# A change to a kernel

A Trainium2 kernel in raw Bass for eight cores. Each change is traced through the code before it is run; then its result is given, and at the end why.

## The inputs

From the reference program:

~~~python
kernel_name = 'mk_prb_d1_jaxref_1024_ba21f0'
def setup_inputs(seed: int = 0):
    np.random.seed(seed)
    _w = jnp.asarray
    def _L0_attn_setup():
        import jax, jax.numpy as jnp
        import numpy as np
        D_MODEL = 1024
        N_HEADS = 16
        HEAD_DIM = D_MODEL // N_HEADS
        ROPE_BASE = 10000.0
        def _rope_tables(T, dtype=jnp.float32):
            half = HEAD_DIM // 2
            inv_freq = 1.0 / ROPE_BASE ** (jnp.arange(0, HEAD_DIM, 2, dtype=jnp.float32) / HEAD_DIM)
            t = jnp.arange(T, dtype=jnp.float32)
            freqs = jnp.einsum('i,j->ij', t, inv_freq)
            return (jnp.cos(freqs).astype(dtype), jnp.sin(freqs).astype(dtype))
        def _apply_rotary(x, cos, sin):
            B, T, H, D = x.shape
            xr = x.reshape(B, T, H, D // 2, 2)
            x0, x1 = (xr[..., 0], xr[..., 1])
            c = cos[None, :, None, :]
            s = sin[None, :, None, :]
            out = jnp.stack([x0 * c - x1 * s, x0 * s + x1 * c], axis=-1)
            return out.reshape(B, T, H, D)
        key = jax.random.key(seed)
        ks = jax.random.split(key, 5)
        x = jax.random.normal(ks[0], (4, 1024, D_MODEL), dtype=jnp.float32)
        init = 1.0 / np.sqrt(D_MODEL)
        Wq = jax.random.uniform(ks[1], (D_MODEL, D_MODEL), jnp.float32, -init, init)
        Wk = jax.random.uniform(ks[2], (D_MODEL, D_MODEL), jnp.float32, -init, init)
        Wv = jax.random.uniform(ks[3], (D_MODEL, D_MODEL), jnp.float32, -init, init)
        Wo = jax.random.uniform(ks[4], (D_MODEL, D_MODEL), jnp.float32, -init, init)
        return {'x': x, 'Wq': Wq, 'Wk': Wk, 'Wv': Wv, 'Wo': Wo}
    _L0_attn_in = _L0_attn_setup()
    def _L0_ffn_setup():
        import jax, jax.numpy as jnp
        import numpy as np
        EMB_DIM = 1024
        HIDDEN = int(2 / 3 * 4 * EMB_DIM)
        NUM_EXPERTS = 8
        TOP_K = 2
        B, S = (4, 1024)
        key = jax.random.key(seed)
        ks = jax.random.split(key, 5)
        sc = 1.0 / np.sqrt(EMB_DIM)
        sh = 1.0 / np.sqrt(HIDDEN)
        return {'x': jax.random.normal(ks[0], (B, S, EMB_DIM), dtype=jnp.float32), 'Wg': jax.random.normal(ks[1], (NUM_EXPERTS, EMB_DIM), dtype=jnp.float32) * sc, 'W1': jax.random.normal(ks[2], (NUM_EXPERTS, HIDDEN, EMB_DIM), dtype=jnp.float32) * sc, 'W2': jax.random.normal(ks[3], (NUM_EXPERTS, HIDDEN, EMB_DIM), dtype=jnp.float32) * sc, 'W3': jax.random.normal(ks[4], (NUM_EXPERTS, EMB_DIM, HIDDEN), dtype=jnp.float32) * sh}
    _L0_ffn_in = _L0_ffn_setup()
    _d = {
        "L0_attn_x": _L0_attn_in["x"],
        "L0_attn_Wq": _L0_attn_in["Wq"],
        "L0_attn_Wk": _L0_attn_in["Wk"],
        "L0_attn_Wv": _L0_attn_in["Wv"],
        "L0_attn_Wo": _L0_attn_in["Wo"],
        "L0_ffn_Wg": _L0_ffn_in["Wg"],
        "L0_ffn_W1": _L0_ffn_in["W1"],
        "L0_ffn_W2": _L0_ffn_in["W2"],
        "L0_ffn_W3": _L0_ffn_in["W3"],
    }
    _x0 = _d["L0_attn_x"]
    _d["L0_attn_x"] = jax.random.normal(jax.random.fold_in(jax.random.key(seed), 1), (8, 2048, 1024), dtype=_x0.dtype)
    del _x0
    return _d
~~~

## The kernel

This version passes the check below. Parts that the changes do not touch are left out, as marked.

~~~python
import contextlib
import numpy as np
import concourse.bacc as bacc
import concourse.bass as bass
import concourse.mybir as mybir
from concourse.bass_utils import run_bass_kernel_spmd
F32 = mybir.dt.float32
BF16 = mybir.dt.bfloat16
I32 = mybir.dt.int32
AF = mybir.ActivationFunctionType
ALU = mybir.AluOpType
AX = mybir.AxisListType
T = 2048
D = 1024
KC = 8
NB = 16
NT = 4
NHP = 8
E = 8
HCH = 22
EPS = 1e-5
SCALE = 0.125
NBLK = 39
SLOTS = NBLK * 128
NPAIR = 20
NGRP = 5
HG = ((0, 6), (6, 12), (12, 17), (17, 22))
NQUAD = 10
AO = 0
QHS = 16384
KHS = 18432
VH = (20480, 22528)
PRB = (24576, 33792)
ATT = 26624
WQB, WQSB, WKB, WKSB = 28672, 29696, 30720, 31744
WVB = 32768
POOLB_N = 35840
RT1, RT2 = 0, 512
DIAG = 2048
A_XN = 0
A_PB = 32768
A_ARF = 104448
A_CSB = 113920
A_XG = 122112
A_XNF = 122112
A_XNR = 130304
A_RT = 163072
A_TMP = 201984
A_KEEP = 210176
A_END = 212800
A_XW = 65536
A_RES = 73728
A_SIL = 65536
A_HID = 67584
A_HST = 201984
A_W3 = (72960, 0)
A_HQ = 49152
A_RS0 = 67584
A_CMB = 72960
def n_groups(q):
    return (q + 4) // 4
def n_chunks(q):
    return ((q + 1) * 128 + 511) // 512
def quad_blocks(q):
    return range(q * 4, min(q * 4 + 4, NBLK))
GROUPS_HP = sum(2 * n_groups(q) for q in range(NB))
CHUNKS_HP = sum(2 * n_chunks(q) for q in range(NB))
UNITS_HP = 2 * NB
NPAIRS = HCH * NPAIR
NUNIT = 8 * NBLK
def build_nc():
    nc = bacc.Bacc("TRN2", target_bir_lowering=False)
    dt = nc.dram_tensor
    x_in = dt("x", [T, D], F32, kind="ExternalInput").ap()
    wq_l = dt("wq_l", [NHP, 128, 1024], F32, kind="ExternalInput").ap()
    wqs_l = dt("wqs_l", [NHP, 128, 1024], F32, kind="ExternalInput").ap()
    wk_l = dt("wk_l", [NHP, 128, 1024], F32, kind="ExternalInput").ap()
    wks_l = dt("wks_l", [NHP, 128, 1024], F32, kind="ExternalInput").ap()
    wv_r = dt("wv_r", [NHP, 128, 1024], F32, kind="ExternalInput").ap()
    wo_r = dt("wo_r", [NHP, 128, 1024], F32, kind="ExternalInput").ap()
    wg_r = dt("wg_r", [128, 64], F32, kind="ExternalInput").ap()
    w12_l = dt("w12_l", [HCH, KC, 128, 2048], F32, kind="ExternalInput").ap()
    w3_l = dt("w3_l", [2, HCH, 128, 4096], F32, kind="ExternalInput").ap()
    ct_in = dt("ct", [128, T], F32, kind="ExternalInput").ap()
    st_in = dt("st", [128, T], F32, kind="ExternalInput").ap()
    i128_in = dt("i128", [128, 128], F32, kind="ExternalInput").ap()
    trineg_in = dt("trineg", [128, 128], F32, kind="ExternalInput").ap()
    rc_in = dt("rc", [128, 560], F32, kind="ExternalInput").ap()
    out = dt("out", [T, D], F32, kind="ExternalOutput").ap()
    xg = dt("xg", [SLOTS, D], BF16).ap()
    hid_d = dt("hid_d", [HCH, 128, SLOTS], BF16).ap()
    y_d = [dt(f"y_d{h}", [SLOTS, 512], F32).ap() for h in range(2)]
    res_d = dt("res_d", [T, D], F32).ap()
    w3_b = dt("w3_b", [2, HCH, 128, 4096], BF16).ap()
    with contextlib.ExitStack() as ctx:
        en = ctx.enter_context
        base = (nc.sbuf_base + 31) // 32 * 32
        en(nc.sbuf_tensor("arena", [128, A_END], mybir.dt.uint8))
        def at(name, shape, dtype, off):
            return nc.alloc_sbuf_tensor_at(name, shape, dtype, offset=base + off)
        xn = at("xn", [128, KC * T], BF16, A_XN)
# ... lines 102 to 112 left out
        zt = at("zt", [128, D], BF16, A_XNR + 32768 + 12 * 544 + 2240 + 768 + 512)
        xgT = at("xgT", [128, KC * SLOTS], BF16, A_XG)
        i128f = at("i128f", [128, 128], F32, A_TMP)
        trineg = at("trineg_s", [128, 128], F32, A_TMP + 512)
        dgb = at("dgb", [128, 256], BF16, A_TMP + 1024)
        stat = at("stat", [128, 64], F32, A_TMP + 1536)
        wgr = at("wgr", [128, 64], F32, A_TMP + 1792)
        i128b = at("i128b", [128, 128], BF16, A_KEEP)
        gts = at("gts", [128, 64], F32, A_KEEP + 256)
        slots = at("slots", [128, 32], I32, A_KEEP + 512)
        tab = at("tab", [128, 64], I32, A_KEEP + 640)
        wo_off = [A_PB + WQB * 2 + i * 2048 for i in range(5)] + [A_CSB + i * 2048 for i in range(3)]
        wo = [at(f"wo{i}", [128, D], BF16, wo_off[i]) for i in range(NHP)]
        xw = [at(f"xw{i}", [128, D], F32, A_XW + i * 4096) for i in range(2)]
        rs = [at(f"rs{i}", [128, D], F32, A_RES + i * 4096) for i in range(2)]
        w12 = [[at(f"w12_{s}_{k}", [128, 2048], BF16, (s * KC + k) * 4096) for k in range(KC)]
               for s in range(2)]
        sil = [at(f"sil{i}", [128, 256], F32, A_SIL + i * 1024) for i in range(2)]
        hid = [at(f"hid{i}", [128, 256], BF16, A_HID + i * 512) for i in range(4)]
        hst = [at(f"hst{i}", [128, 1024], BF16, A_HST + i * 2048) for i in range(2)]
        w3 = [[at(f"w3_{s}_{c}", [128, 4096], BF16, A_W3[s] + c * 8192) for c in range(6)]
              for s in range(2)]
        hq = [at(f"hq{i}", [128, 6 * 512], BF16, A_HQ + i * 6144) for i in range(3)]
        yac = at("yac", [128, NBLK * 512], F32, A_XG)
        ya = [at(f"ya{i}", [128, 512], F32, A_TMP + i * 2048) for i in range(2)]
        yb = [at(f"yb{i}", [128, 512], F32, A_TMP + 4096 + i * 2048) for i in range(2)]
# ... lines 139 to 142 left out
        pp = en(nc.psum_tensor("pp", [128, 4096], F32))
        def sem(n):
            return en(nc.semaphore(n))
# ... lines 146 to 153 left out
        d_w12 = (sem("d_w120"), sem("d_w121"))
        d_hst = (sem("d_hst0"), sem("d_hst1"))
# ... lines 156 to 167 left out
        v_var, v_rstd, v_xn, v_xnf = sem("v_var"), sem("v_rstd"), sem("v_xn"), sem("v_xnf")
        v_mask, v_dm, v_rt = sem("v_mask"), sem("v_dm"), sem("v_rt")
        a_sd, a_xnr, a_xn, a_e2 = sem("a_sd"), sem("a_xnr"), sem("a_xn"), sem("a_e2")
        p_xt, p_gate, p_rank = sem("p_xt"), sem("p_gate"), sem("p_rank")
        p_qk, p_v, p_sc, p_tr, p_pv, p_wo = (sem("p_qk"), sem("p_v"), sem("p_sc"),
                                             sem("p_tr"), sem("p_pv"), sem("p_wo"))
        v_rope, v_diag, v_dgb, v_cast, v_wo = (sem("v_rope"), sem("v_diag"), sem("v_dgb"),
                                               sem("v_cast"), sem("v_wo"))
        a_v, a_exp, a_ao = sem("a_v"), sem("a_exp"), sem("a_ao")
        p_h, p_tp, a_sil, a_ev, v_hid = sem("p_h"), sem("p_tp"), sem("a_sil"), sem("a_ev"), sem("v_hid")
        p_y, v_y, v_cmb = sem("p_y"), sem("v_y"), sem("v_cmb")
        block = en(nc.Block())
        xn_kt = xn[:].rearrange("p (k t) -> p k t", k=KC)
        xgT_ks = xgT[:].rearrange("p (k t) -> p k t", k=KC)
        yac_jn = yac[:].rearrange("p (j n) -> p j n", j=NBLK)
        gate_ps = pp[:, 3584:3712]
        rank_ps = pp[:, 3840:3976]
        @block.sync
        def _(e):
# ... lines 187 to 199 left out
            e.wait_ge(p_gate, NB)
            e.wait_ge(v_rt, 2)
            for r in range(8):
                e.dma_start_transpose(xgT_ks[:, :, r * 624:(r + 1) * 624],
# ... lines 204 to 211 left out
                    e.dma_start(xw[b % 2][:],
                                x_in[(b + 2) * 128:(b + 3) * 128, :]).then_inc(d_xw[b % 2], 16)
            for c in range(HCH):
                for gi in range(NGRP):
                    g = c * NGRP + gi
                    w = min(1024, SLOTS - gi * 1024)
                    e.wait_ge(a_ev, g + 1)
                    e.dma_start(hid_d[c, :, gi * 1024:gi * 1024 + w],
                                hst[g % 2][:, 0:w]).then_inc(d_hst[g % 2], 16)
                if c == 2:
                    e.wait_ge(d_res[0], 16 * NB // 2)
                    e.wait_ge(d_res[1], 16 * NB // 2)
                    e.wait_ge(d_cv[0], 16 * HG[0][1])
                    for cc in range(HG[0][1]):
                        e.dma_start(w3[0][cc][:], w3_b[0, cc]).then_inc(d_w3[0], 16)
            e.wait_ge(p_h, NPAIRS)
            e.wait_ge(d_hst[0], 16 * HCH * NGRP // 2)
            e.wait_ge(d_hst[1], 16 * HCH * NGRP // 2)
            e.wait_ge(d_xgT, 16 * 8)
            n_quad = 0
            for h in range(2):
                for c0, c1 in HG:
                    for q in range(NQUAD):
                        w = len(quad_blocks(q)) * 128
                        ring = n_quad % 3
                        if n_quad >= 3:
                            po = n_quad - 3
                            e.wait_ge(p_y, (po // NQUAD) * NBLK + min((po % NQUAD) * 4 + 4, NBLK))
                        hv = hq[ring][:].rearrange("p (c t) -> p c t", c=6)
                        e.dma_start(hv[:, 0:c1 - c0, 0:w],
# ... lines 242 to 249 left out
        def _(e):
            e.memset(zt[:], 0.0).then_inc(g_zero, 1)
            e.dma_start(csb[:, 0:T], ct_in).then_inc(c_ct, 16)
            e.dma_start(csb[:, T:2 * T], st_in).then_inc(c_st, 16)
            e.dma_start(i128b[:], i128_in).then_inc(c_i128b, 16)
            for hp in range(NHP):
                if hp == 0:
# ... lines 257 to 268 left out
                if hp == 0:
                    e.wait_ge(v_rt, 1)
                    e.wait_ge(d_zero, 16 * NBLK)
                    for b in range(NB):
                        for k in range(2):
                            e.indirect_dma_start(
                                xg[:, :], bass.IndirectOffsetOnAxis(ap=slots[:, k * NB + b:k * NB + b + 1], axis=0),
                                xnr[:, b * D:(b + 1) * D], None).then_inc(d_scat, 16)
                for m in range(hp * 6, min(hp * 6 + 6, 2 * HCH)):
                    h, c = m // HCH, m % HCH
                    gh = sum(c >= c1 for _, c1 in HG)
                    e.dma_start(w3_b[h, c], w3_l[h, c]).then_inc(d_cv[h * 4 + gh], 16)
            e.wait_ge(p_v, 4 * NHP)
            e.wait_ge(p_qk, 16 * NHP)
            for i in range(5):
                e.dma_start(wo[i][:], wo_r[i]).then_inc(d_wo, 16)
            for k in range(KC):
                e.dma_start(w12[0][k][:], w12_l[0, k]).then_inc(d_w12[0], 16)
            e.wait_ge(v_rope, NHP * NT)
            for i in range(5, NHP):
                e.dma_start(wo[i][:], wo_r[i]).then_inc(d_wo, 16)
            e.wait_ge(p_wo, 2 * NB)
            for c in range(1, HCH):
                if c >= 2:
                    e.wait_ge(p_h, NPAIR * (c - 1))
                for k in range(KC):
                    e.dma_start(w12[c % 2][k][:], w12_l[c, k]).then_inc(d_w12[c % 2], 16)
            e.wait_ge(d_y, 16 * NQUAD)
            e.wait_ge(a_ev, HCH * NGRP)
            for i in range(2):
                e.wait_ge(d_hst[i], 16 * HCH * NGRP // 2)
            for tb in range(NB):
                if tb >= 2:
                    e.wait_ge(d_out[tb % 2], 16 * (tb // 2))
                e.indirect_dma_start(ya[tb % 2][:], None, y_d[0][:, :], bass.IndirectOffsetOnAxis(
                    ap=slots[:, tb:tb + 1], axis=0)).then_inc(d_g[tb % 2], 16)
                e.indirect_dma_start(yb[tb % 2][:], None, y_d[0][:, :], bass.IndirectOffsetOnAxis(
                    ap=slots[:, NB + tb:NB + tb + 1], axis=0)).then_inc(d_g[tb % 2], 16)
            e.wait_ge(p_y, 7 * NBLK)
            e.wait_ge(d_y, 16 * 2 * NQUAD)
            for tb in range(NB):
                if tb >= 8:
                    e.wait_ge(d_out2[tb % 8], 16)
                e.indirect_dma_start(ya2[tb % 8][:], None, y_d[1][:, :], bass.IndirectOffsetOnAxis(
                    ap=slots[:, tb:tb + 1], axis=0)).then_inc(d_g2[tb % 8], 16)
                e.indirect_dma_start(yb2[tb % 8][:], None, y_d[1][:, :], bass.IndirectOffsetOnAxis(
                    ap=slots[:, NB + tb:NB + tb + 1], axis=0)).then_inc(d_g2[tb % 8], 16)
        @block.tensor
        def _(e):
            e.wait_ge(c_i128f, 16)
            e.wait_ge(c_wgr, 16)
            def gate(b):
                e.wait_ge(v_xnf, b + 1)
                for kc in range(KC):
                    r = e.matmul(pp[:, 3584 + b * 8:3592 + b * 8],
                                 xnf[b % 2][:, kc * 128:(kc + 1) * 128],
                                 wgr[:, kc * 8:(kc + 1) * 8], start=kc == 0, stop=kc == KC - 1)
                r.then_inc(p_gate, 1)
# ... lines 327 to 343 left out
                             rcs[:, 432:560],
                             rt[0][:, b * 8:(b + 1) * 8].unsqueeze(1).to_broadcast([128, NB - b, 8]),
                             start=False, stop=b == NB - 1)
            r.then_inc(p_rank, 1)
            e.wait_ge(a_xn, NB)
            e.wait_ge(v_xnf, NB)
            reg_e = [e.alloc_register(f"blk{i}") for i in range(NBLK)]
            n_chunk, n_group = 0, 0
            bank_group = {4: 0, 5: 0}
            def second_half(hp, q, a, unit, n_group):
                e.wait_ge(v_dgb, unit + 1)
                for g in range(n_groups(q)):
                    bank = 4 + g % 2
                    if bank_group[bank]:
                        e.wait_ge(v_cast, bank_group[bank])
                    for j in range(min(4, q + 1 - g * 4)):
                        kb = g * 4 + j
                        r = e.matmul(pp[:, bank * 512 + j * 128:bank * 512 + (j + 1) * 128],
                                     pb[:, PRB[a] + kb * 128:PRB[a] + (kb + 1) * 128],
                                     dgb[:, a * 128:(a + 1) * 128], start=True, stop=True)
                    r.then_inc(p_tr, 1)
                    n_group += 1
                    bank_group[bank] = n_group
                e.wait_ge(v_cast, n_group)
                if a == 0 and hp * NB + q > 0:
                    e.wait_ge(a_ao, hp * NB + q)
                reg = 3072 + (q % 2) * 128
                vb = VH[hp % 2]
                for kb in range(q + 1):
                    r = e.matmul(pp[64 * a:64 * a + 64, reg:reg + 128],
                                 pb[:, vb + kb * 128 + 64 * a:vb + kb * 128 + 64 * a + 64],
                                 pb[:, ATT + kb * 128:ATT + (kb + 1) * 128],
                                 start=kb == 0, stop=kb == q,
                                 tile_position=(0, 64) if a else None)
                r.then_inc(p_pv, 1)
                return n_group
            for hp in range(NHP):
# ... lines 381 to 412 left out
                for qb in range(NB):
                    for a in range(2):
# ... lines 415 to 420 left out
                        for c in range(n_chunks(qb)):
                            w = min(512, (qb + 1) * 128 - c * 512)
                            e.matmul(pp[:, sb0 + c * 512:sb0 + c * 512 + w],
                                     pb[64 * a:64 * a + 64, QHS + qb * 128:QHS + (qb + 1) * 128],
# ... lines 425 to 427 left out
                            n_group = second_half(hp, (qb * 2 + a - 1) // 2, (a + 1) % 2,
                                                  unit - 1, n_group)
                n_group = second_half(hp, NB - 1, 1, (hp + 1) * UNITS_HP - 1, n_group)
                if hp == 0:
                    e.wait_ge(v_rt, 2)
                    for i in range(NBLK):
                        e.reg_load(reg_e[i], tab[0:1, i:i + 1])
            e.wait_ge(a_ao, NHP * NB)
            e.wait_ge(d_wo, 16 * NHP)
            for b in range(NB):
                for n in range(2):
                    k = b * 2 + n
                    bank = 6 + k % 2
# ... lines 441 to 445 left out
                                     wo[hp][:, n * 512:(n + 1) * 512],
                                     start=hp == 0, stop=hp == NHP - 1)
                    r.then_inc(p_wo, 1)
            e.wait_ge(d_xgT, 16 * 8)
            e.wait_ge(a_exp, NHP * UNITS_HP)
            e.wait_ge(v_cast, n_group)
            def transposes(n):
                c, pi = n // NPAIR, n % NPAIR
                g = n // 4
                if pi % 4 == 0 and g >= 2:
                    e.wait_ge(a_ev, g - 1)
                e.wait_ge(v_hid, n + 1)
                tp = pp[:, (4 + g % 2) * 512:(5 + g % 2) * 512].bitcast(BF16)
                for j in range(min(2, NBLK - pi * 2)):
                    o = (pi % 4) * 256 + j * 128
                    r = e.transpose(tp[:, o:o + 128], hid[n % 4][:, j * 128:(j + 1) * 128], i128b[:])
                r.then_inc(p_tp, 1)
            for n in range(NPAIRS):
                c, pi = n // NPAIR, n % NPAIR
                if pi == 0:
                    e.wait_ge(d_w12[c % 2], 16 * KC * (c // 2 + 1))
                if n >= 4:
                    e.wait_ge(v_hid, n - 3)
                for j in range(min(2, NBLK - pi * 2)):
                    i = pi * 2 + j
                    v = e.snap(reg_e[i], min_val=0, max_val=1792)
                    for k in range(KC):
                        e.compute_val(v * 2 + (base + ((c % 2) * KC + k) * 4096))
                    po = (n % 4) * 512 + j * 256
                    for k in range(KC):
                        r = e.matmul(pp[:, po:po + 256],
                                     xgT[:, k * SLOTS + i * 128:k * SLOTS + (i + 1) * 128],
                                     w12[c % 2][k][:, bass.ds(v, 256)],
                                     start=k == 0, stop=k == KC - 1)
                r.then_inc(p_h, 1)
                if n >= 2:
                    transposes(n - 2)
            transposes(NPAIRS - 2)
            transposes(NPAIRS - 1)
            e.wait_ge(a_ev, HCH * NGRP)
            e.wait_ge(v_hid, NPAIRS)
            for h in range(2):
                for gh, (c0, c1) in enumerate(HG):
                    s = h * 4 + gh
                    n_prev = sum(HG[t % 4][1] - HG[t % 4][0] for t in range(s % 2, s + 1, 2))
                    e.wait_ge(d_w3[s % 2], 16 * n_prev)
                    for q in range(NQUAD):
                        n_quad = s * NQUAD + q
                        e.wait_ge(d_hq[n_quad % 3], 16 * (n_quad // 3 + 1))
                        for i in quad_blocks(q):
                            u = s * NBLK + i
                            if u >= 6:
                                e.wait_ge(v_y, u - 5)
                            v = e.snap(e.snap(reg_e[i], min_val=0, max_val=1792) * 2)
                            for c in range(c1 - c0):
                                e.compute_val(v * 2 + (base + A_W3[s % 2] + c * 8192))
                            bank = u % 6
                            for c in range(c1 - c0):
                                ho = c * 512 + (i % 4) * 128
                                r = e.matmul(pp[:, bank * 512:(bank + 1) * 512],
                                             hq[n_quad % 3][:, ho:ho + 128],
                                             w3[s % 2][c][:, bass.ds(v, 512)],
                                             start=c == 0, stop=c == c1 - c0 - 1)
                            r.then_inc(p_y, 1)
        @block.scalar
        def _(e):
            def rows(b):
                e.wait_ge(v_xn, b + 1)
                e.copy(xnr[:, b * D:(b + 1) * D], xt[b][:]).then_inc(a_xnr, 1)
            def cols(b):
                e.wait_ge(v_xnf, b + 1)
                e.copy(xn_kt[:, :, b * 128:(b + 1) * 128],
                       xnf[b % 2][:].rearrange("p (k t) -> p k t", k=KC)).then_inc(a_xn, 1)
            for g in range(4):
                e.wait_ge(v_var, g + 1)
# ... lines 521 to 532 left out
            for hp in range(NHP):
                for g4 in range(4):
# ... lines 535 to 538 left out
                    vo = VH[hp % 2] + g4 * 512
                    e.copy(pb[:, vo:vo + 512], pp[:, bank * 512:(bank + 1) * 512]).then_inc(a_v, 1)
                for qb in range(NB):
                    for a in range(2):
# ... lines 543 to 552 left out
                        e.activation(pb[:, PRB[a] + qb * 128:PRB[a] + (qb + 1) * 128],
                                     arf[:, DIAG + a * 128:DIAG + (a + 1) * 128], AF.Exp,
                                     bias=stat[:, s + 1:s + 2], scale=SCALE,
                                     accum_out=stat[:, s + 3:s + 4]).then_inc(a_exp, 1)
                        if a == 0 and qb > 0:
                            q = qb - 1
                            reg = 3072 + (q % 2) * 128
                            e.wait_ge(p_pv, unit)
                            e.copy(pb[:, AO + hp * T + q * 128:AO + hp * T + (q + 1) * 128],
                                   pp[:, reg:reg + 128]).then_inc(a_ao, 1)
                q = NB - 1
                reg = 3072 + (q % 2) * 128
                e.wait_ge(p_pv, (hp + 1) * UNITS_HP)
                e.copy(pb[:, AO + hp * T + q * 128:AO + hp * T + (q + 1) * 128],
                       pp[:, reg:reg + 128]).then_inc(a_ao, 1)
            def evict(g):
                w = min(1024, SLOTS - (g % NGRP) * 1024)
                e.wait_ge(p_tp, g * 4 + 4)
                if g >= 2:
                    e.wait_ge(d_hst[g % 2], 16 * (g // 2))
                tp = pp[:, (4 + g % 2) * 512:(5 + g % 2) * 512].bitcast(BF16)
                e.copy(hst[g % 2][:, 0:w], tp[:, 0:w]).then_inc(a_ev, 1)
            e.wait_ge(v_wo, 2 * NB)
            for n in range(NPAIRS):
                w = min(2, NBLK - (n % NPAIR) * 2)
                e.wait_ge(p_h, n + 1)
                if n >= 2:
                    e.wait_ge(v_hid, n - 1)
                hv = pp[:, (n % 4) * 512:(n % 4) * 512 + 512].rearrange("p (j s) -> p j s", j=2)
                e.activation(sil[n % 2][:].rearrange("p (j s) -> p j s", j=2)[:, 0:w, :],
                             hv[:, 0:w, 0:128], AF.Silu).then_inc(a_sil, 1)
                if n % 4 == 1 and n >= 5:
                    evict(n // 4 - 1)
            evict(HCH * NGRP - 1)
            def store_y(h, q):
                blks = quad_blocks(q)
                e.wait_ge(v_y, (h * 4 + 3) * NBLK + blks[-1] + 1)
                e.dma_start(y_d[h][blks[0] * 128:(blks[-1] + 1) * 128, :]
                            .rearrange("(j p) n -> p j n", p=128),
                            yac_jn[:, blks[0]:blks[-1] + 1, :]).then_inc(d_y, 16)
            def load_w3(i):
                h, (c0, c1) = i // 4, HG[i % 4]
                e.wait_ge(d_cv[i], 16 * (c1 - c0))
                for cc in range(c0, c1):
                    e.dma_start(w3[i % 2][cc - c0][:], w3_b[h, cc]).then_inc(d_w3[i % 2], 16)
            e.wait_ge(p_h, NPAIRS)
            e.wait_ge(a_ev, HCH * NGRP)
            for i in range(2):
                e.wait_ge(d_hst[i], 16 * HCH * NGRP // 2)
            load_w3(1)
            for i in range(2, 5):
                e.wait_ge(p_y, (i - 1) * NBLK)
                load_w3(i)
            for q in range(NQUAD):
                store_y(0, q)
            e.wait_ge(p_y, 4 * NBLK)
            load_w3(5)
            for tb in range(NB):
                if tb == 8:
                    e.wait_ge(p_y, 5 * NBLK)
                    load_w3(6)
                if tb >= 2:
# ... lines 615 to 618 left out
            for tb in (14, 15):
                e.wait_ge(v_cmb, tb + 1)
                e.dma_start(out[tb * 128:(tb + 1) * 128, 0:512], ya[tb % 2][:]).then_inc(d_out[tb % 2], 16)
            e.wait_ge(p_y, 6 * NBLK)
            load_w3(7)
            e.wait_ge(p_y, 7 * NBLK)
            for tb in range(8):
                e.dma_start(rb2[tb][:], res_d[tb * 128:(tb + 1) * 128, 512:1024]).then_inc(d_rb2[tb], 16)
# ... lines 627 to 635 left out
        def _(e):
            n_step = 0
            def step(r):
                nonlocal n_step
                n_step += 1
                r.then_inc(v_step, 1)
                e.wait_ge(v_step, n_step)
            mv = lnst[:, 0:32].rearrange("p (b s) -> p b s", s=2)
            def stats(g):
                e.wait_ge(d_x[g], 16 * 4)
                for b in range(g * 4, g * 4 + 4):
                    e.bn_stats(bns[:, b * 12:b * 12 + 6], xt[b][:, 0:512])
                    r = e.bn_stats(bns[:, b * 12 + 6:b * 12 + 12], xt[b][:, 512:1024])
                step(r)
                for b in range(g * 4, g * 4 + 4):
                    r = e.bn_aggr(lnst[:, b * 2:b * 2 + 2], bns[:, b * 12:b * 12 + 12])
                step(r)
                e.tensor_scalar(lnst[:, 48 + g * 4:52 + g * 4], mv[:, g * 4:g * 4 + 4, 1], EPS, None,
                                ALU.add).then_inc(v_var, 1)
            def norm(g):
                e.wait_ge(a_sd, g + 1)
                step(e.reciprocal(lnst[:, 64 + g * 4:68 + g * 4], lnst[:, 32 + g * 4:36 + g * 4]))
                step(e.scalar_tensor_tensor(lnst[:, 80 + g * 4:84 + g * 4], mv[:, g * 4:g * 4 + 4, 0],
                                            -1.0, lnst[:, 64 + g * 4:68 + g * 4], ALU.mult, ALU.mult))
                for b in range(g * 4, g * 4 + 4):
                    e.tensor_scalar(xt[b][:], xt[b][:], lnst[:, 64 + b:65 + b], lnst[:, 80 + b:81 + b],
                                    ALU.mult, ALU.add).then_inc(v_xn, 1)
            def gather_cols(b):
                e.wait_ge(p_xt, b + 1)
                if b >= 2:
                    e.wait_ge(p_gate, b - 1)
                    e.wait_ge(a_xn, b - 1)
                o = (b % 2) * 1024
                e.tensor_copy(xnf[b % 2][:], pp[:, o:o + 1024]).then_inc(v_xnf, 1)
            stats(0)
            for g in range(4):
# ... lines 672 to 674 left out
                for b in range(g * 4, g * 4 + 4):
                    gather_cols(b)
            def be(i):
                return rt[i][:, 0:128].rearrange("p (b e) -> p b e", e=8)
            def cb(a):
                return a.unsqueeze(2).to_broadcast([128, NB, 8])
            lg, oh1, oh2, ta, tb_ = be(1), be(2), be(3), be(4), be(5)
# ... lines 682 to 709 left out
            step(e.memset(st8[:, 32:40], 0.0))
            step(e.tensor_tensor_scan(st8[:, 8:16], st8[:, 24:32], st8[:, 0:8], 0.0, ALU.mult, ALU.add))
            step(e.tensor_tensor(st8[:, 16:24], st8[:, 8:16], st8[:, 0:8], ALU.subtract))
            step(e.scalar_tensor_tensor(be(4), st8[:, 16:24].unsqueeze(1).to_broadcast([128, NB, 8]),
                                        128.0, be(7), ALU.mult, ALU.add))
            e.tensor_tensor(be(5), oh1, be(4), ALU.mult)
            step(e.tensor_tensor(be(10), oh2, be(4), ALU.mult))
            e.reduce_sum(rt[6][:, 48:64], be(5), axis=AX.X)
            step(e.reduce_sum(rt[6][:, 64:80], be(10), axis=AX.X))
            e.tensor_copy(slots[:], rt[6][:, 48:80]).then_inc(v_rt, 1)
            gt = rt[11][0:1, 0:40]
            step(e.memset(gt, 0.0))
            for ex in range(1, E):
                step(e.scalar_tensor_tensor(gt[:, 0:NBLK], rcs[0:1, 256:256 + NBLK], st8[0:1, 16 + ex:17 + ex],
                                            gt[:, 0:NBLK], ALU.is_ge, ALU.add))
            e.tensor_scalar(tab[0:1, 0:NBLK], gt[:, 0:NBLK], 256.0, None, ALU.mult).then_inc(v_rt, 1)
            e.wait_ge(a_e2, 1)
            step(e.tensor_scalar(gts[:, 48:64], gts[:, 32:48], 1.0, None, ALU.add))
            step(e.reciprocal(gts[:, 0:16], gts[:, 48:64]))
            step(e.tensor_tensor(gts[:, 16:32], gts[:, 32:48], gts[:, 0:16], ALU.mult))
            e.wait_ge(v_rt, 2)
            e.wait_ge(c_ct, 16)
            e.wait_ge(c_st, 16)
# ... lines 733 to 737 left out
            r1, r2 = arf[:, RT1:RT1 + 512], arf[:, RT2:RT2 + 512]
            def cast_groups(hp, q, unit, n_group):
                if unit > 0:
                    e.wait_ge(p_pv, unit)
                for g in range(n_groups(q)):
                    bank = 4 + g % 2
                    w = min(4, q + 1 - g * 4) * 128
                    e.wait_ge(p_tr, n_group + 1)
                    e.tensor_copy(pb[:, ATT + g * 512:ATT + g * 512 + w],
                                  pp[:, bank * 512:bank * 512 + w]).then_inc(v_cast, 1)
                    n_group += 1
                return n_group
            for hp in range(NHP):
# ... lines 751 to 768 left out
                for qb in range(NB):
                    for a in range(2):
# ... lines 771 to 800 left out
                        e.tensor_scalar(dgb[:, a * 128:(a + 1) * 128], i128b[:],
                                        stat[:, s + 5:s + 6], None, ALU.mult).then_inc(v_dgb, 1)
                n_group = cast_groups(hp, NB - 1, (hp + 1) * UNITS_HP - 1, n_group)
            for b in range(NB):
# ... lines 805 to 811 left out
                    e.tensor_tensor(rs[b % 2][:, n * 512:(n + 1) * 512],
                                    xw[b % 2][:, n * 512:(n + 1) * 512],
                                    pp[:, bank * 512:(bank + 1) * 512], ALU.add).then_inc(v_wo, 1)
            for n in range(NPAIRS):
                w = min(2, NBLK - (n % NPAIR) * 2)
                e.wait_ge(a_sil, n + 1)
                if n >= 4:
                    e.wait_ge(p_tp, n - 3)
                hv = pp[:, (n % 4) * 512:(n % 4) * 512 + 512].rearrange("p (j s) -> p j s", j=2)
                e.tensor_tensor(hid[n % 4][:].rearrange("p (j s) -> p j s", j=2)[:, 0:w, :],
                                sil[n % 2][:].rearrange("p (j s) -> p j s", j=2)[:, 0:w, :],
                                hv[:, 0:w, 128:256], ALU.mult).then_inc(v_hid, 1)
            def combine(tb):
                p = tb % 2
                e.wait_ge(d_rb[p], 16 * (tb // 2 + 1))
                e.wait_ge(d_g[p], 32 * (tb // 2 + 1))
                step(e.scalar_tensor_tensor(ya[p][:], ya[p][:], gts[:, tb:tb + 1], rb[p][:],
                                            ALU.mult, ALU.add))
                e.scalar_tensor_tensor(ya[p][:], yb[p][:], gts[:, 16 + tb:17 + tb], ya[p][:],
                                       ALU.mult, ALU.add).then_inc(v_cmb, 1)
            n_cmb = 0
            for s in range(8):
                for i in range(NBLK):
                    u = s * NBLK + i
                    bank = u % 6
                    yj = yac[:, i * 512:(i + 1) * 512]
# ... lines 838 to 842 left out
                    else:
                        e.wait_ge(v_y, u - NBLK + 1)
                        e.tensor_tensor(yj, yj, pp[:, bank * 512:(bank + 1) * 512],
                                        ALU.add).then_inc(v_y, 1)
# ... lines 847 to 849 left out
            for tb in range(NB):
# ... lines 851 to 855 left out
                e.scalar_tensor_tensor(ya2[p][:], yb2[p][:], gts[:, 16 + tb:17 + tb], ya2[p][:],
                                       ALU.mult, ALU.add).then_inc(v_cmb, 1)
    return nc
def _lhsT_tiles(w):
    return np.ascontiguousarray(
        w.reshape(8, 128, 8, 128).transpose(0, 3, 2, 1).reshape(8, 128, 1024))
def _swap_rows(w):
    return np.ascontiguousarray(w.reshape(-1, 2, w.shape[-1])[:, ::-1, :].reshape(w.shape))
def kernel(L0_attn_x, L0_attn_Wq, L0_attn_Wk, L0_attn_Wv, L0_attn_Wo,
# ... lines 865 to 878 left out
    wv_r = _lhsT_tiles(Wv)
    wo_r = np.ascontiguousarray(Wo.T.reshape(8, 128, 1024))
    wg_r = np.ascontiguousarray(Wg.reshape(8, 8, 128).transpose(2, 1, 0).reshape(128, 64))
    HPAD = HCH * 128
    W1p = np.zeros((E, HPAD, D), np.float32)
    W1p[:, :2730] = W1
    W2p = np.zeros((E, HPAD, D), np.float32)
    W2p[:, :2730] = W2
    W3p = np.zeros((E, D, HPAD), np.float32)
    W3p[:, :, :2730] = W3
    w12 = np.stack([W1p, W2p], 0).reshape(2, E, HCH, 128, 8, 128)
    w12_l = np.ascontiguousarray(w12.transpose(2, 4, 5, 1, 0, 3)).reshape(HCH, 8, 128, 2048)
    w3_l = np.ascontiguousarray(
        W3p.reshape(E, 2, 512, HCH, 128).transpose(1, 3, 4, 0, 2)).reshape(2, HCH, 128, 4096)
    inv_freq = 1.0 / (10000.0 ** (np.arange(0, 64, 2, dtype=np.float64) / 64.0))
    tt = np.arange(T, dtype=np.float64)
    fr = np.outer(tt, inv_freq)
    cosv = np.cos(fr)
# ... lines 897 to 900 left out
    sgn = np.where(p % 2 == 0, -1.0, 1.0)
    st = (sinv[:, fi].T * sgn[:, None]).astype(np.float32)
    i128 = np.eye(128, dtype=np.float32)
    qi = np.arange(128)[:, None]
# ... lines 905 to 907 left out
    rc[:, 0:128] = np.tile(8.0 - np.arange(8), 16)[None, :]
    rc[:, 128:256] = np.tile(128.0 * np.arange(16), 8)[None, :]
# ... lines 910 to 923 left out
~~~

## The check

Each version is built for the chip and then run in the instruction-level simulator with its race detector on. The run must end, and the outputs must be finite and agree with the reference within bounds. A version can fail by a data race, a semaphore race, a deadlock, NaN or inf, wrong values, a read of memory that it has not written, or a refusal by the build. The simulator fills memory that was never written with NaN and refuses most reads of bytes that still belong to an earlier tile. The race detector takes semaphore waits and drains, with what follows from them, as order. Queue order serves between TensorE's matmuls and transposes, except in the row-tile case below; on another engine it does not order a compute instruction's write after an earlier compute instruction's read, whatever the distance. It also counts as data races, when nothing orders them, two engines on one PSUM bank and 32-partition quadrant, reads included; two matmuls from different row tiles of one tiling mode into one bank and quadrant; and two Pool instructions in which different Q7 cores both read or both write the same 16 partitions, the cores being counted from each operand's start partition. A wait on an engine's compute instruction covers its earlier compute instructions. Most reads of SBUF or PSUM bytes last written under another tensor's name are refused, padding included.

## Change 1, to the kernel above

~~~diff
--- before.py
+++ after.py
@@ -79,7 +79,7 @@
     wv_r = dt("wv_r", [NHP, 128, 1024], F32, kind="ExternalInput").ap()
     wo_r = dt("wo_r", [NHP, 128, 1024], F32, kind="ExternalInput").ap()
     wg_r = dt("wg_r", [128, 64], F32, kind="ExternalInput").ap()
-    w12_l = dt("w12_l", [HCH, KC, 128, 2048], F32, kind="ExternalInput").ap()
+    w12_l = dt("w12_l", [HCH, 2 * KC, 128, 1024], F32, kind="ExternalInput").ap()
     w3_l = dt("w3_l", [2, HCH, 128, 4096], F32, kind="ExternalInput").ap()
     ct_in = dt("ct", [128, T], F32, kind="ExternalInput").ap()
     st_in = dt("st", [128, T], F32, kind="ExternalInput").ap()
@@ -125,10 +125,9 @@
         wo = [at(f"wo{i}", [128, D], BF16, wo_off[i]) for i in range(NHP)]
         xw = [at(f"xw{i}", [128, D], F32, A_XW + i * 4096) for i in range(2)]
         rs = [at(f"rs{i}", [128, D], F32, A_RES + i * 4096) for i in range(2)]
-        w12 = [[at(f"w12_{s}_{k}", [128, 2048], BF16, (s * KC + k) * 4096) for k in range(KC)]
+        w12 = [[at(f"w12_{s}_{i}", [128, 1024], BF16, (s * 2 * KC + i) * 2048) for i in range(2 * KC)]
                for s in range(2)]
         sil = [at(f"sil{i}", [128, 256], F32, A_SIL + i * 1024) for i in range(2)]
-        hid = [at(f"hid{i}", [128, 256], BF16, A_HID + i * 512) for i in range(4)]
         hst = [at(f"hst{i}", [128, 1024], BF16, A_HST + i * 2048) for i in range(2)]
         w3 = [[at(f"w3_{s}_{c}", [128, 4096], BF16, A_W3[s] + c * 8192) for c in range(6)]
               for s in range(2)]
@@ -174,7 +173,7 @@
         v_rope, v_diag, v_dgb, v_cast, v_wo = (sem("v_rope"), sem("v_diag"), sem("v_dgb"),
                                                sem("v_cast"), sem("v_wo"))
         a_v, a_exp, a_ao = sem("a_v"), sem("a_exp"), sem("a_ao")
-        p_h, p_tp, a_sil, a_ev, v_hid = sem("p_h"), sem("p_tp"), sem("a_sil"), sem("a_ev"), sem("v_hid")
+        p_h, a_sil, v_hid = sem("p_h"), sem("a_sil"), sem("v_hid")
         p_y, v_y, v_cmb = sem("p_y"), sem("v_y"), sem("v_cmb")
         block = en(nc.Block())
         xn_kt = xn[:].rearrange("p (k t) -> p k t", k=KC)
@@ -215,7 +214,7 @@
                 for gi in range(NGRP):
                     g = c * NGRP + gi
                     w = min(1024, SLOTS - gi * 1024)
-                    e.wait_ge(a_ev, g + 1)
+                    e.wait_ge(v_hid, 4 * (g + 1))
                     e.dma_start(hid_d[c, :, gi * 1024:gi * 1024 + w],
                                 hst[g % 2][:, 0:w]).then_inc(d_hst[g % 2], 16)
                 if c == 2:
@@ -282,7 +281,7 @@
             e.wait_ge(p_qk, 16 * NHP)
             for i in range(5):
                 e.dma_start(wo[i][:], wo_r[i]).then_inc(d_wo, 16)
-            for k in range(KC):
+            for k in range(2 * KC):
                 e.dma_start(w12[0][k][:], w12_l[0, k]).then_inc(d_w12[0], 16)
             e.wait_ge(v_rope, NHP * NT)
             for i in range(5, NHP):
@@ -291,10 +290,10 @@
             for c in range(1, HCH):
                 if c >= 2:
                     e.wait_ge(p_h, NPAIR * (c - 1))
-                for k in range(KC):
+                for k in range(2 * KC):
                     e.dma_start(w12[c % 2][k][:], w12_l[c, k]).then_inc(d_w12[c % 2], 16)
             e.wait_ge(d_y, 16 * NQUAD)
-            e.wait_ge(a_ev, HCH * NGRP)
+            e.wait_ge(v_hid, NPAIRS)
             for i in range(2):
                 e.wait_ge(d_hst[i], 16 * HCH * NGRP // 2)
             for tb in range(NB):
@@ -347,7 +346,7 @@
             r.then_inc(p_rank, 1)
             e.wait_ge(a_xn, NB)
             e.wait_ge(v_xnf, NB)
-            reg_e = [e.alloc_register(f"blk{i}") for i in range(NBLK)]
+            reg_h = [e.alloc_register(f"blk{i}") for i in range(NBLK)]
             n_chunk, n_group = 0, 0
             bank_group = {4: 0, 5: 0}
             def second_half(hp, q, a, unit, n_group):
@@ -431,7 +430,7 @@
                 if hp == 0:
                     e.wait_ge(v_rt, 2)
                     for i in range(NBLK):
-                        e.reg_load(reg_e[i], tab[0:1, i:i + 1])
+                        e.reg_load(reg_h[i], tab[0:1, i:i + 1])
             e.wait_ge(a_ao, NHP * NB)
             e.wait_ge(d_wo, 16 * NHP)
             for b in range(NB):
@@ -449,40 +448,26 @@
             e.wait_ge(d_xgT, 16 * 8)
             e.wait_ge(a_exp, NHP * UNITS_HP)
             e.wait_ge(v_cast, n_group)
-            def transposes(n):
-                c, pi = n // NPAIR, n % NPAIR
-                g = n // 4
-                if pi % 4 == 0 and g >= 2:
-                    e.wait_ge(a_ev, g - 1)
-                e.wait_ge(v_hid, n + 1)
-                tp = pp[:, (4 + g % 2) * 512:(5 + g % 2) * 512].bitcast(BF16)
-                for j in range(min(2, NBLK - pi * 2)):
-                    o = (pi % 4) * 256 + j * 128
-                    r = e.transpose(tp[:, o:o + 128], hid[n % 4][:, j * 128:(j + 1) * 128], i128b[:])
-                r.then_inc(p_tp, 1)
             for n in range(NPAIRS):
                 c, pi = n // NPAIR, n % NPAIR
                 if pi == 0:
-                    e.wait_ge(d_w12[c % 2], 16 * KC * (c // 2 + 1))
+                    e.wait_ge(d_w12[c % 2], 32 * KC * (c // 2 + 1))
                 if n >= 4:
                     e.wait_ge(v_hid, n - 3)
                 for j in range(min(2, NBLK - pi * 2)):
                     i = pi * 2 + j
-                    v = e.snap(reg_e[i], min_val=0, max_val=1792)
-                    for k in range(KC):
-                        e.compute_val(v * 2 + (base + ((c % 2) * KC + k) * 4096))
-                    po = (n % 4) * 512 + j * 256
-                    for k in range(KC):
-                        r = e.matmul(pp[:, po:po + 256],
-                                     xgT[:, k * SLOTS + i * 128:k * SLOTS + (i + 1) * 128],
-                                     w12[c % 2][k][:, bass.ds(v, 256)],
-                                     start=k == 0, stop=k == KC - 1)
+                    v = e.snap(reg_h[i], min_val=0, max_val=896)
+                    for m in range(2):
+                        for k in range(KC):
+                            e.compute_val(v * 2 + (base + ((c % 2) * 2 * KC + m * KC + k) * 2048))
+                    for m in range(2):
+                        po = (n % 4) * 512 + j * 256 + m * 128
+                        for k in range(KC):
+                            r = e.matmul(pp[:, po:po + 128], w12[c % 2][m * KC + k][:, bass.ds(v, 128)],
+                                         xgT[:, k * SLOTS + i * 128:k * SLOTS + (i + 1) * 128],
+                                         start=k == 0, stop=k == KC - 1)
                 r.then_inc(p_h, 1)
-                if n >= 2:
-                    transposes(n - 2)
-            transposes(NPAIRS - 2)
-            transposes(NPAIRS - 1)
-            e.wait_ge(a_ev, HCH * NGRP)
+            e.wait_ge(v_hid, NPAIRS)
             e.wait_ge(v_hid, NPAIRS)
             for h in range(2):
                 for gh, (c0, c1) in enumerate(HG):
@@ -496,7 +481,7 @@
                             u = s * NBLK + i
                             if u >= 6:
                                 e.wait_ge(v_y, u - 5)
-                            v = e.snap(e.snap(reg_e[i], min_val=0, max_val=1792) * 2)
+                            v = e.snap(e.snap(reg_h[i], min_val=0, max_val=896) * 4)
                             for c in range(c1 - c0):
                                 e.compute_val(v * 2 + (base + A_W3[s % 2] + c * 8192))
                             bank = u % 6
@@ -565,13 +550,6 @@
                 e.wait_ge(p_pv, (hp + 1) * UNITS_HP)
                 e.copy(pb[:, AO + hp * T + q * 128:AO + hp * T + (q + 1) * 128],
                        pp[:, reg:reg + 128]).then_inc(a_ao, 1)
-            def evict(g):
-                w = min(1024, SLOTS - (g % NGRP) * 1024)
-                e.wait_ge(p_tp, g * 4 + 4)
-                if g >= 2:
-                    e.wait_ge(d_hst[g % 2], 16 * (g // 2))
-                tp = pp[:, (4 + g % 2) * 512:(5 + g % 2) * 512].bitcast(BF16)
-                e.copy(hst[g % 2][:, 0:w], tp[:, 0:w]).then_inc(a_ev, 1)
             e.wait_ge(v_wo, 2 * NB)
             for n in range(NPAIRS):
                 w = min(2, NBLK - (n % NPAIR) * 2)
@@ -581,9 +559,6 @@
                 hv = pp[:, (n % 4) * 512:(n % 4) * 512 + 512].rearrange("p (j s) -> p j s", j=2)
                 e.activation(sil[n % 2][:].rearrange("p (j s) -> p j s", j=2)[:, 0:w, :],
                              hv[:, 0:w, 0:128], AF.Silu).then_inc(a_sil, 1)
-                if n % 4 == 1 and n >= 5:
-                    evict(n // 4 - 1)
-            evict(HCH * NGRP - 1)
             def store_y(h, q):
                 blks = quad_blocks(q)
                 e.wait_ge(v_y, (h * 4 + 3) * NBLK + blks[-1] + 1)
@@ -596,7 +571,7 @@
                 for cc in range(c0, c1):
                     e.dma_start(w3[i % 2][cc - c0][:], w3_b[h, cc]).then_inc(d_w3[i % 2], 16)
             e.wait_ge(p_h, NPAIRS)
-            e.wait_ge(a_ev, HCH * NGRP)
+            e.wait_ge(v_hid, NPAIRS)
             for i in range(2):
                 e.wait_ge(d_hst[i], 16 * HCH * NGRP // 2)
             load_w3(1)
@@ -722,7 +697,7 @@
             for ex in range(1, E):
                 step(e.scalar_tensor_tensor(gt[:, 0:NBLK], rcs[0:1, 256:256 + NBLK], st8[0:1, 16 + ex:17 + ex],
                                             gt[:, 0:NBLK], ALU.is_ge, ALU.add))
-            e.tensor_scalar(tab[0:1, 0:NBLK], gt[:, 0:NBLK], 256.0, None, ALU.mult).then_inc(v_rt, 1)
+            e.tensor_scalar(tab[0:1, 0:NBLK], gt[:, 0:NBLK], 128.0, None, ALU.mult).then_inc(v_rt, 1)
             e.wait_ge(a_e2, 1)
             step(e.tensor_scalar(gts[:, 48:64], gts[:, 32:48], 1.0, None, ALU.add))
             step(e.reciprocal(gts[:, 0:16], gts[:, 48:64]))
@@ -815,10 +790,12 @@
             for n in range(NPAIRS):
                 w = min(2, NBLK - (n % NPAIR) * 2)
                 e.wait_ge(a_sil, n + 1)
-                if n >= 4:
-                    e.wait_ge(p_tp, n - 3)
+                g = n // 4
+                if n % 4 == 0 and g >= 2:
+                    e.wait_ge(d_hst[g % 2], 16 * (g // 2))
                 hv = pp[:, (n % 4) * 512:(n % 4) * 512 + 512].rearrange("p (j s) -> p j s", j=2)
-                e.tensor_tensor(hid[n % 4][:].rearrange("p (j s) -> p j s", j=2)[:, 0:w, :],
+                ho = (n % 4) * 256
+                e.tensor_tensor(hst[g % 2][:, ho:ho + 256].rearrange("p (j s) -> p j s", j=2)[:, 0:w, :],
                                 sil[n % 2][:].rearrange("p (j s) -> p j s", j=2)[:, 0:w, :],
                                 hv[:, 0:w, 128:256], ALU.mult).then_inc(v_hid, 1)
             def combine(tb):
@@ -887,7 +864,7 @@
     W3p = np.zeros((E, D, HPAD), np.float32)
     W3p[:, :, :2730] = W3
     w12 = np.stack([W1p, W2p], 0).reshape(2, E, HCH, 128, 8, 128)
-    w12_l = np.ascontiguousarray(w12.transpose(2, 4, 5, 1, 0, 3)).reshape(HCH, 8, 128, 2048)
+    w12_l = np.ascontiguousarray(w12.transpose(2, 0, 4, 5, 1, 3)).reshape(HCH, 16, 128, 1024)
     w3_l = np.ascontiguousarray(
         W3p.reshape(E, 2, 512, HCH, 128).transpose(1, 3, 4, 0, 2)).reshape(2, HCH, 128, 4096)
     inv_freq = 1.0 / (10000.0 ** (np.arange(0, 64, 2, dtype=np.float64) / 64.0))
~~~

### Trace

1. Hunks in order.
 - `w12_l` becomes [22, 16, 128, 1024].
 - `w12` becomes 16 tiles of 2048 bytes per slot, and `hid` is dropped.
 - Semaphores `p_tp` and `a_ev` are dropped.
 - Sync stores now wait on `v_hid`.
 - Pool issues 16 loads per chunk, and its `a_ev` wait becomes `v_hid`.
 - `reg_e` is renamed `reg_h`.
 - On TensorE the transposes go, the matmul operands swap, and outputs are 128 wide.
 - The `w3` offset becomes register times 4.
 - On ScalarE `evict` goes and the wait before `load_w3(1)` changes.
 - `tab` is scaled by 128 instead of 256.
 - VectorE writes `hst` directly after a `d_hst` wait.
 - The host layout of `w12_l` changes.

2. Host layout. `w12` before the transpose has axes (m, E, chunk, hidden, k, d). `transpose(2, 0, 4, 5, 1, 3)` gives (chunk, m, k, d, E, hidden), reshaped to [22, 16, 128, 1024]. Tile index is m*8+k, the partition is d, and the column is e*128+hidden. The matmul uses `w12[c % 2][m * KC + k][:, bass.ds(v, 128)]`, and `tab` now holds e*128. Expert 7 gives 896, and 896+128 = 1024 is the tile's end. The indices match.

3. Addresses. Tile (s, i) lies at (s*16+i)*2048, and `compute_val` uses `((c % 2) * 2 * KC + m * KC + k) * 2048` plus v*2 bytes. For c=1, m=1, k=7 both give (16+15)*2048 = 63488. The tiles end at 65536, as before, where `sil` starts. For `w3`, 896*4 = 3584 and 3584+512 = 4096, the tile width. No access passes an end.

4. Does the operand swap compute the right orientation? The Trainium skill, on TensorE, gives `lhsT.T @ rhs`. lhsT is [d, hidden], rhs is [d, slots], so the output is [hidden, slots] summed over k. The old path made [slots, hidden] and transposed it, so `hid_d[c, :, slots]` holds the same matrix. Both operands are bf16 in SBUF with 128 partitions; the output is fp32, 128 columns in one bank. A register offset on the stationary operand is new; nothing printed forbids it, and the Trainium skill does not say otherwise.

5. PSUM groups. For pair n, bank n%4 takes columns j*256 + m*128: offsets 0, 128, 256, 384. Each group of eight runs to `stop` before the next `start`. A later start clears written-bits of the whole bank but not data, and no earlier group adds again. Nothing is lost. `hv[:, 0:w, 0:128]` is m=0 (W1) and `128:256` is m=1 (W2), so Silu is applied to the W1 half.

6. Bank sharing. At n=4 TensorE rewrites bank 0 after `wait_ge(v_hid, n - 3)`, value 1: VectorE finished pair 0, and it had waited `a_sil` 1, so ScalarE's read is finished too. At n=200 it waits 197, pair 196, same bank. Silu and the product of one pair share a bank, and `wait_ge(a_sil, n + 1)` orders them. Neighbouring pairs use other banks. At n=0 the earlier waits on `a_exp` and `v_cast` remain.

7. `hst` contents. g = n//4, and each chunk has 20 pairs, so five groups: no group straddles chunks. Pairs 0 to 3 fill columns 0, 256, 512, 768 of `hst[0]`. Pair 19 of a chunk has w=1, filling 768:896. The store for gi=4 has w = 4992-4096 = 896, so it reads no unwritten column. It waits `v_hid` 4*(g+1): 4 first, 440 last, all four writes.

8. `hst` reuse. At n=8, g=2, VectorE waits `d_hst[0]` >= 16: store 0. At n=12, `d_hst[1]` >= 16. At n=436, g=109, `d_hst[1]` >= 16*54: stores 1 through 107 odd are 54 stores. Store g cannot be issued before VectorE writes it, so no other increment can meet the wait. The removed `evict` carried this same wait, now moved to the new writer.

9. First write of `hst[0]` covers A_TMP, so `i128f`, `trineg`, `dgb`, `stat` and `wgr` die sooner. Could an earlier reader still run? VectorE's n=0 waits `a_sil` 1; ScalarE's Silu follows its `stat` reads and `p_h` 1; TensorE's `p_h` follows its reads of `dgb` and `i128f`. VectorE's own `stat` reads need more than queue order: the last one increments `v_dgb`, which TensorE waits on in `second_half` before `p_h`, which returns through `a_sil`. Thus they are ordered. Tensors placed in left-out lines 102-112 and 139-142 cannot be checked by address.

10. Cycle question: VectorE needs stores, sync stores need `v_hid`. Group 2 needs store 0, which needs only pairs 0 to 3. At c==2 sync also waits `d_res` and `d_cv[0]`; `d_cv` comes from Pool's attention loop, earlier in its queue than any wait on `p_h`. The `d_res` stores are left out, untouched. VectorE stalls at most until sync resumes. No cycle shows.

11. Weight loads. PE waits `32 * KC * (c // 2 + 1)`: 256 for c=0, against 16 loads of 16. For c=2, 512. Chunk 2's loads follow `p_h` >= 20, after chunk 0's wait has passed. Last c=21: 256*11 = 2816, eleven odd chunks. Counts agree, and reuse of slot 0 waits on every matmul of chunk 0.

12. Removed waits. `p_tp` guarded `hid`, which is gone. `a_ev` before the second phase guarded banks 4 and 5; these are now last read under `v_cast`, waited at `wait_ge(v_cast, n_group)`. `sil[n%2]` is still protected by `v_hid` n-1. The `hq` ring's third buffer overlaps `sil`; sync's last store waited `v_hid` 440, so every read of `sil` is over. ScalarE waits `p_h` and `v_hid` 440 before `load_w3(1)` overwrites `w12`. Pool's gather into `ya`, overlapping `hst`, waits `v_hid` 440 and both `d_hst` totals of 880.

13. Sync's early `w3[0]` load (72960 to 122112) covers `xw[1]`'s tail, `rs`, and `wo`. It follows `v_hid` >= 60, reached after all `v_wo` adds, which follow the `wo` matmuls; `d_res` covers the stores of `rs`. Closed.

14. Registers. 39 for blocks, up to 16 addresses per block now, and a few temporaries, about 58, where eight addresses stood before. The limit is not stated, so this remains an unmeasured risk. The duplicated `wait_ge(v_hid, NPAIRS)` is harmless. Leftover uses of `a_ev` or `hid` do not show in printed code.

15. Weighing: no fault follows from the printed lines. The riskiest new access is VectorE's write into `hst`, closed by `e.wait_ge(d_hst[g % 2], 16 * (g // 2))` and by the `a_sil` chain for the older tensors. Remaining doubt is a build refusal over registers or the register-addressed stationary operand. The forecast is a pass.

Verdict before the run: it passes the check (chance of passing: 83 in 100).

### Result

The version passed the check. It also gave the right result on a Trainium2 chip.

## Why change 1 passed

A near version read memory that it had not written, or went out of bounds:

~~~text
RuntimeError: Attempt to read data for sbuf tensor w12_0_0_110 (id: 68) accessed memory that's potentially conflicting with
  - w12m_0_0_142 (line 100, 
~~~

From that version to this one:

~~~diff
--- before.py
+++ after.py
@@ -80,5 +80,5 @@
     wo_r = dt("wo_r", [NHP, 128, 1024], F32, kind="ExternalInput").ap()
     wg_r = dt("wg_r", [128, 64], F32, kind="ExternalInput").ap()
-    w12_l = dt("w12_l", [HCH, KC, 128, 2048], F32, kind="ExternalInput").ap()
+    w12_l = dt("w12_l", [HCH, 2 * KC, 128, 1024], F32, kind="ExternalInput").ap()
     w3_l = dt("w3_l", [2, HCH, 128, 4096], F32, kind="ExternalInput").ap()
     ct_in = dt("ct", [128, T], F32, kind="ExternalInput").ap()
@@ -128,6 +128,4 @@
         w12 = [[at(f"w12_{s}_{i}", [128, 1024], BF16, (s * 2 * KC + i) * 2048) for i in range(2 * KC)]
                for s in range(2)]
-        w12m = [[at(f"w12m_{s}_{i}", [128, 2048], BF16, (s * KC + i) * 4096) for i in range(KC)]
-                for s in range(2)]
         sil = [at(f"sil{i}", [128, 256], F32, A_SIL + i * 1024) for i in range(2)]
         hst = [at(f"hst{i}", [128, 1024], BF16, A_HST + i * 2048) for i in range(2)]
@@ -284,6 +282,6 @@
             for i in range(5):
                 e.dma_start(wo[i][:], wo_r[i]).then_inc(d_wo, 16)
-            for k in range(KC):
-                e.dma_start(w12m[0][k][:], w12_l[0, k]).then_inc(d_w12[0], 16)
+            for k in range(2 * KC):
+                e.dma_start(w12[0][k][:], w12_l[0, k]).then_inc(d_w12[0], 16)
             e.wait_ge(v_rope, NHP * NT)
             for i in range(5, NHP):
@@ -293,6 +291,6 @@
                 if c >= 2:
                     e.wait_ge(p_h, NPAIR * (c - 1))
-                for k in range(KC):
-                    e.dma_start(w12m[c % 2][k][:], w12_l[c, k]).then_inc(d_w12[c % 2], 16)
+                for k in range(2 * KC):
+                    e.dma_start(w12[c % 2][k][:], w12_l[c, k]).then_inc(d_w12[c % 2], 16)
             e.wait_ge(d_y, 16 * NQUAD)
             e.wait_ge(v_hid, NPAIRS)
@@ -454,5 +452,5 @@
                 c, pi = n // NPAIR, n % NPAIR
                 if pi == 0:
-                    e.wait_ge(d_w12[c % 2], 16 * KC * (c // 2 + 1))
+                    e.wait_ge(d_w12[c % 2], 32 * KC * (c // 2 + 1))
                 if n >= 4:
                     e.wait_ge(v_hid, n - 3)
@@ -867,6 +865,5 @@
     W3p[:, :, :2730] = W3
     w12 = np.stack([W1p, W2p], 0).reshape(2, E, HCH, 128, 8, 128)
-    w12_l = np.ascontiguousarray(w12.transpose(2, 0, 4, 5, 1, 3).reshape(HCH, 8, 2, 128, 1024)
-                                 .transpose(0, 1, 3, 2, 4)).reshape(HCH, 8, 128, 2048)
+    w12_l = np.ascontiguousarray(w12.transpose(2, 0, 4, 5, 1, 3)).reshape(HCH, 16, 128, 1024)
     w3_l = np.ascontiguousarray(
         W3p.reshape(E, 2, 512, HCH, 128).transpose(1, 3, 4, 0, 2)).reshape(2, HCH, 128, 4096)
~~~

The place most easily broken is the split of the expert weights into 1024-column tiles. Both sides must use the same tensors. Pool fills them with `e.dma_start(w12[0][k][:], w12_l[0, k])`, and for later chunks with `w12[c % 2][k]`, over `range(2 * KC)`. TensorE reads `w12[c % 2][m * KC + k][:, bass.ds(v, 128)]`. The wait `32 * KC * (c // 2 + 1)` is 256 for chunk 0, the sum of 16 loads of 16.

The near version loaded through a second name. `w12m[0][0]` lies at bytes 0 to 4096, over `w12[0][0]` and `w12[0][1]`. Its host layout put the two 1024-column tiles side by side, so the bytes appear to be the same, and its wait of `16 * KC` matched its eight loads. The message names exactly this pair, `w12_0_0_110` read against `w12m_0_0_142`. The deciding rule is the check's: most reads of SBUF or PSUM bytes last written under another tensor's name are refused, this one among them. No chip run of the near version is shown.

The other new risk, VectorE writing `hst` directly, is held by `e.wait_ge(d_hst[g % 2], 16 * (g // 2))`, and sync's store by `e.wait_ge(v_hid, 4 * (g + 1))`.

The trace in hindsight. The forecast was right. Steps 2, 3 and 11 decide the weight path: layout, tile starts up to 63488, and semaphore totals of 256 and 2816. Steps 7, 8 and 9 close the direct `hst` writes. The trace never asked under which name the loaded weight bytes are written and read, the point on which the near version failed; the printed loads and matmul close it. The result settles step 14's doubt about registers and step 4's about a register-addressed stationary operand. Step 9 left addresses in unprinted lines open, step 10 relied on unprinted `d_res` stores, and step 14's register total was a guess.

To carry over. When a change re-tiles a buffer, check that the loads write the same named tensors that the matmuls read, and that the wait equals the new number of loads times 16. For most reads, matching bytes and addresses do not satisfy this check if an overlapping alias made the last write.
